# A change to a kernel

A Trainium2 kernel in Tile. Each change is traced through the code before it is run; then its result is given, and at the end why.

## The inputs

From the reference program:

~~~python
kernel_name = 'mk_macaron_d1_jaxref_r4_1d248c'
_drawn_inputs = setup_inputs
def setup_inputs(seed: int=0):
    np.random.seed(seed)
    _w = jnp.asarray
    def _L0_attn_setup():
        import jax, jax.numpy as jnp
        import numpy as np
        import math
        B, S, D = (4, 512, 256)
        H = 16
        HD = D // H
        DL = 64
        LAMBDA_DECAY = 0.01
        key = jax.random.key(seed)
        ks = jax.random.split(key, 8)
        sc = lambda fan_in: 1.0 / math.sqrt(fan_in)
        return {'x': jax.random.normal(ks[0], (B, S, D), dtype=jnp.float32), 'W_q': jax.random.normal(ks[1], (D, D), dtype=jnp.float32) * sc(D), 'W_k': jax.random.normal(ks[2], (D, D), dtype=jnp.float32) * sc(D), 'W_v': jax.random.normal(ks[3], (D, D), dtype=jnp.float32) * sc(D), 'W_o': jax.random.normal(ks[4], (D, D), dtype=jnp.float32) * sc(D), 'W_down_kv': jax.random.normal(ks[5], (D, DL), dtype=jnp.float32) * sc(D), 'W_up_k': jax.random.normal(ks[6], (DL, D), dtype=jnp.float32) * sc(DL), 'W_up_v': jax.random.normal(ks[7], (DL, D), dtype=jnp.float32) * sc(DL)}
    _L0_attn_in = _L0_attn_setup()
    def _L0_ffn_setup():
        import jax, jax.numpy as jnp
        import numpy as np
        EMBED = 256
        NUM_EXPERTS = 8
        TOP_K = 2
        key = jax.random.key(seed)
        ks = jax.random.split(key, 6)
        scale = EMBED ** (-0.5)
        return {'x': jax.random.normal(ks[0], (4, 1024, EMBED), jnp.float32), 'router_w': jax.random.normal(ks[1], (EMBED, NUM_EXPERTS), jnp.float32) * scale, 'router_b': jnp.zeros((NUM_EXPERTS,), jnp.float32), 'we_gate': jax.random.normal(ks[2], (NUM_EXPERTS, EMBED, EMBED), jnp.float32) * scale, 'we_up': jax.random.normal(ks[3], (NUM_EXPERTS, EMBED, EMBED), jnp.float32) * scale, 'we_down': jax.random.normal(ks[4], (NUM_EXPERTS, EMBED, EMBED), jnp.float32) * scale}
    _L0_ffn_in = _L0_ffn_setup()
    _d = {'L0_attn_x': _L0_attn_in['x'], 'L0_attn_W_q': _L0_attn_in['W_q'], 'L0_attn_W_k': _L0_attn_in['W_k'], 'L0_attn_W_v': _L0_attn_in['W_v'], 'L0_attn_W_o': _L0_attn_in['W_o'], 'L0_attn_W_down_kv': _L0_attn_in['W_down_kv'], 'L0_attn_W_up_k': _L0_attn_in['W_up_k'], 'L0_attn_W_up_v': _L0_attn_in['W_up_v'], 'L0_ffn_router_w': _L0_ffn_in['router_w'], 'L0_ffn_router_b': _L0_ffn_in['router_b'], 'L0_ffn_we_gate': _L0_ffn_in['we_gate'], 'L0_ffn_we_up': _L0_ffn_in['we_up'], 'L0_ffn_we_down': _L0_ffn_in['we_down']}
    _x0 = _d['L0_attn_x']
    _d['L0_attn_x'] = jax.random.normal(jax.random.fold_in(jax.random.key(seed), 1), (16, 1024, 256), dtype=_x0.dtype)
    del _x0
    return _d
def setup_inputs(seed=0):
    import zlib
    import numpy as np
    out = dict(_drawn_inputs(seed))
    spreads = {'L0_ffn_router_b': (0.0, 0.1)}
    factors = {}
    for name, (base, spread) in spreads.items():
        noise = np.random.default_rng([zlib.crc32(name.encode()), seed]).standard_normal(out[name].shape)
        drawn = base * np.exp(spread * noise) if base else spread * noise
        out[name] = jnp.asarray(drawn.astype(out[name].dtype))
    for name, factor in factors.items():
        out[name] = (out[name] * factor).astype(out[name].dtype)
    return out
~~~

## The kernel

This version passes the check below. Parts that the changes do not touch are left out, as marked.

~~~python
from collections import deque
from contextlib import ExitStack
import numpy as np
import concourse.bass as bass
import concourse.tile as tile
from concourse import mybir
from concourse.bass import IndirectOffsetOnAxis, ds
F32 = mybir.dt.float32
F32R = mybir.dt.float32r
I32 = mybir.dt.int32
AF = mybir.ActivationFunctionType
ALU = mybir.AluOpType
AX = mybir.AxisListType
PSUM = bass.MemoryType.PSUM
DRAM = bass.MemoryType.DRAM
PE = mybir.EngineType.PE
P = 128
D = 256
E = 8
S = 1024
H = 16
HD = 16
LAM = 0.01
EPS = 1e-5
VW = HD + 1
# ... lines 26 to 42 left out
class InOrder:
    def __init__(self, tc, eng):
        self.tc, self.eng = tc, eng
    def __getattr__(self, nm):
        f = getattr(self.eng, nm)
        def g(*a, **k):
            r = f(*a, **k)
            self.tc.keep_in_program_order(r)
            return r
        return g
def ntiles(ct):
    return (2 * ct) // P + E - 1
class Moe:
    def __init__(self, tc, ctx, ins, chunks, tag, xs, ys):
        self.tc, self.nc, self.ins, self.chunks, self.tag = tc, tc.nc, ins, chunks, tag
        self.xs, self.ys = xs, ys
        self.info = {}
        nc = tc.nc
        self.pe = InOrder(tc, nc.tensor)
        mk = lambda n, b, **k: ctx.enter_context(tc.tile_pool(name=n + tag, bufs=b, **k))
        self.cp = mk("cp", 1)
        self.px = mk("px", 3)
        self.pn = mk("pn", 8)
        self.pr = mk("pr", 2)
        self.p3 = mk("p3", 3)
        self.pc = mk("pc", 2)
        self.ps_t = mk("ps_t", 3, space=PSUM)
        self.ps_g = mk("ps_g", 2, space=PSUM)
        self.ps_y = mk("ps_y", 1, space=PSUM)
        self.ps_r = mk("ps_r", 2, space=PSUM)
        cp = self.cp
        t = tag
        self.ident = cp.tile([P, P], F32, name="ident" + t)
        nc.sync.dma_start(self.ident, ins["c_ident"])
        self.tri = cp.tile([P, P], F32, name="tri" + t)
        nc.sync.dma_start(self.tri, ins["c_tri"])
        self.ones = cp.tile([P, P], F32, name="ones" + t)
        nc.vector.memset(self.ones, 1.0)
        self.rw = cp.tile([P, 2, E], F32, name="rw" + t)
        nc.sync.dma_start(self.rw, ins["L0_ffn_router_w"].rearrange("(k p) e -> p k e", p=P))
        self.rb = cp.tile([P, E], F32, name="rb" + t)
        nc.sync.dma_start(self.rb, ins["L0_ffn_router_b"].unsqueeze(0).to_broadcast([P, E]))
        nt = ins["c_ti"].shape[1] // E
        self.ti = cp.tile([1, nt, E], F32, name="ti" + t)
        nc.sync.dma_start(self.ti.rearrange("p n e -> p (n e)"), ins["c_ti"])
        self.desc = cp.tile([P, E], F32, name="desc" + t)
        for e in range(E):
            nc.vector.memset(self.desc[:, e : e + 1], float(E - e))
        self.mhalf = cp.tile([P, 4], F32, name="mhalf" + t)
        nc.vector.memset(self.mhalf, -0.5)
        self.W1 = cp.tile([P, E, 2, 2, 512], F32R, name="W1" + t)
        self.W2 = cp.tile([P, E, 2, 2, D], F32R, name="W2" + t)
    def load_weights(self):
# ... lines 96 to 100 left out
        for e in range(E):
            wa = self.px.tile([P, 4, D], F32, name="xt" + self.tag)
            for j, nm in enumerate(("L0_ffn_we_gate", "L0_ffn_we_up")):
                nc.scalar.dma_start(
                    wa.rearrange("p (k j) n -> p k j n", j=2)[:, :, j, :], ins[nm][e].rearrange("(k p) n -> p k n", p=P)
                )
            wb = self.px.tile([P, 4, D], F32, name="xt" + self.tag)
            nc.scalar.dma_start(wb[:, 0:2], ins["L0_ffn_we_down"][e].rearrange("(k p) n -> p k n", p=P))
            for src, dst in (
                (wa.rearrange("p (k j) n -> p k (j n)", j=2), self.W1[:, e]),
                (wb[:, 0:2], self.W2[:, e]),
            ):
                nc.scalar.activation(dst[:, 0], src, AF.Copy)
                nc.vector.tensor_tensor(dst[:, 1], src, dst[:, 0].bitcast(F32), ALU.subtract)
            yield
    def n_route(self, c):
        return self.chunks[c][1] // 512 * 6
    def n_scatter(self, c):
        return self.chunks[c][1] // 128
    def n_combine(self, c):
        return self.chunks[c][1] // 512 * 5
    def route(self, c, xin):
        nc, tc = self.nc, self.tc
        c0, ct = self.chunks[c]
        G4 = ct // 512
        G = ct // P
        NT = ntiles(ct)
        t = self.tag
        pr = self.pr
        MG = max(n for _, n in self.chunks) // P
        MNT = ntiles(max(n for _, n in self.chunks))
        lg = pr.tile([P, MG, E], F32, name="lg" + t)[:, :G]
        xns = []
        for g in range(G4):
            r0 = c0 + g * 512
            xt = self.px.tile([P, 4, D], F32, name="xt" + t)
            nc.sync.dma_start(xt, xin[r0 : r0 + 512, :].rearrange("(p a) d -> p a d", a=4))
            st = self.p3.tile([P, 4, 6], F32, name="st" + t)
            mv = self.p3.tile([P, 4, 2], F32, name="mv" + t)
            for a in range(4):
                nc.vector.bn_stats(st[:, a], xt[:, a])
                nc.vector.bn_aggr(mv[:, a], st[:, a])
            rs = self.p3.tile([P, 4], F32, name="rs" + t)
            nc.vector.tensor_scalar(rs, mv[:, :, 1], EPS, None, ALU.add)
            rs2 = self.p3.tile([P, 4], F32, name="rs2" + t)
            nc.gpsimd.tensor_tensor(rs2, rs, self.mhalf, ALU.pow)
            yield
            xn = self.pn.tile([P, 4, D], F32, name="xn" + t)
            xns.append(xn)
            for a in range(4):
                nc.vector.tensor_scalar(xn[:, a], xt[:, a], mv[:, a, 0:1], rs2[:, a : a + 1], ALU.subtract, ALU.mult)
            yield
            for h in range(2):
                tp = self.ps_t.tile([P, 4, P], F32, name="tp" + t)
                for a in range(2):
                    for k in range(2):
                        self.pe.transpose(tp[:, a * 2 + k], xn[:, h * 2 + a, k * P : k * P + P], self.ident)
                xT = self.p3.tile([P, 4, P], F32, name="xT" + t, bufs=2)
                nc.scalar.activation(xT, tp, AF.Copy)
                yield
                lp = self.ps_r.tile([P, 2, E], F32, name="lp" + t, tag="rr" + t)
                for a in range(2):
                    for k in range(2):
                        self.pe.matmul(lp[:, a], xT[:, a * 2 + k], self.rw[:, k], start=(k == 0), stop=(k == 1), skip_group_check=True)
                nc.vector.tensor_tensor(
                    lg[:, g * 4 + h * 2 : g * 4 + h * 2 + 2], lp, self.rb.unsqueeze(1).to_broadcast([P, 2, E]), ALU.add
                )
                yield
        self.info[c] = (lg, xns)
    def slots(self, c):
        nc, tc = self.nc, self.tc
        ct = self.chunks[c][1]
        G = ct // P
        NT = ntiles(ct)
        t = self.tag
        pr = self.pr
        MG = max(n for _, n in self.chunks) // P
        MNT = ntiles(max(n for _, n in self.chunks))
        lg, xns = self.info[c]
        V = nc.vector
        f3 = lambda nm: pr.tile([P, MG, E], F32, name=nm + t, bufs=1)[:, :G]
        f2 = lambda nm, dt=F32, b=1: pr.tile([P, MG], dt, name=nm + t, bufs=b)[:, :G]
        f1 = lambda nm, dt=F32: pr.tile([P, E], dt, name=nm + t, bufs=1)
        bc = lambda ap: ap.unsqueeze(2).to_broadcast([P, G, E])
        bg = lambda ap: ap.unsqueeze(1).to_broadcast([P, G, E])
        oh = []
        ms = []
        src = lg
        for j in range(2):
            m = f2(f"m{j}")
            V.tensor_reduce(m, src, AX.X, ALU.max)
            eq = f3("eq")
            V.tensor_tensor(eq, src, bc(m), ALU.is_equal)
            V.tensor_tensor(eq, eq, bg(self.desc), ALU.mult)
            fm = f2("fm")
            V.tensor_reduce(fm, eq, AX.X, ALU.max)
            o = f3(f"oh{j}")
            V.tensor_tensor(o, eq, bc(fm), ALU.is_equal)
            oh.append(o)
            ms.append(m)
            if j == 0:
                l2 = f3("l2")
                V.scalar_tensor_tensor(l2, o, -3.0e38, lg, ALU.mult, ALU.add)
                src = l2
            yield
        dm = f2("dm")
        V.tensor_tensor(dm, ms[1], ms[0], ALU.subtract)
        ex = f2("ex")
        nc.scalar.activation(ex, dm, AF.Exp)
        den = f2("den")
        V.tensor_scalar(den, ex, 1.0, 2.0, ALU.add, ALU.mult)
        w1 = f2("w1", F32, 3)
        w2 = f2("w2", F32, 3)
        V.reciprocal(w1, den)
        V.tensor_tensor(w2, w1, ex, ALU.mult)
        ohs = f3("ohs")
        V.tensor_tensor(ohs, oh[0], oh[1], ALU.add)
        yield
        pre = self.ps_r.tile([P, MG, E], F32, name="pre" + t, tag="rr" + t)[:, :G]
        self.pe.matmul(pre, self.tri, ohs, start=True, stop=True)
        cnt = self.ps_r.tile([P, MG, E], F32, name="cnt" + t, tag="rr" + t)[:, :G]
        self.pe.matmul(cnt, self.ones, ohs, start=True, stop=True)
        sc = [f3("sc0"), f3("sc1")]
        V.tensor_copy(sc[0], cnt)
# ... lines 225 to 256 left out
        sl = []
# ... lines 258 to 266 left out
        cmp = pr.tile([1, MNT, E], F32, name="cmp" + t, bufs=1)[:, :NT]
        V.tensor_tensor(cmp, self.ti[:, :NT], end[0:1].unsqueeze(1).to_broadcast([1, NT, E]), ALU.is_ge)
        ef = pr.tile([1, MNT], F32, name="ef" + t, bufs=1)[:, :NT]
        V.tensor_reduce(ef, cmp, AX.X, ALU.add)
        ei = pr.tile([1, MNT, 2], I32, name="ei" + t)[:, :NT]
        V.tensor_scalar(ei[:, :, 0], ef, float(E - 1), 2048.0, ALU.min, ALU.mult)
        V.tensor_scalar(ei[:, :, 1], ef, float(E - 1), 1024.0, ALU.min, ALU.mult)
        yield
        self.info[c] = (sl, w1, w2, ei, xns)
    def scatter(self, c):
        nc, tc = self.nc, self.tc
        ct = self.chunks[c][1]
        sl, xns = self.info[c][0], self.info[c][4]
        xs = self.xs[c % 2]
        grp = f"sc{self.tag}{c}"
        first = True
        for g in range(ct // 512):
            for a in range(4):
                for j in range(2):
                    col = g * 4 + a
                    r = nc.gpsimd.indirect_dma_start(
                        out=xs[0 : ntiles(ct) * P, :],
                        out_offset=IndirectOffsetOnAxis(ap=sl[j][:, col : col + 1], axis=0),
                        in_=xns[g][:, a, :],
                        in_offset=None,
                    )
                    if not first:
                        tc.declare_no_dep(r.ins, group=grp, reason="slots are distinct")
                    tc.add_to_no_dep_group(grp, r.ins)
                    first = False
                yield
    def experts(self, c):
        nc = self.nc
        t = self.tag
        _, ct = self.chunks[c]
        NT = ntiles(ct)
        ei = self.info[c][3]
        xs, ys = self.xs[c % 2], self.ys[c % 2]
        st = {}
        xl = {}
        def load(i):
            n = min(2, NT - i)
            x = self.p3.tile([P, 2, D], F32, name="xe" + t, bufs=2)
            nc.sync.dma_start(x[:, :n], xs[i * P : (i + n) * P, :].rearrange("(a p) d -> p a d", p=P))
            for j in range(n):
                xl[i + j] = x[:, j]
        def split(src, nm):
            hi = self.p3.tile([P, 2, P], F32R, name=nm + "h" + t)
            lo = self.p3.tile([P, 2, P], F32R, name=nm + "l" + t)
            nc.scalar.activation(hi, src, AF.Copy)
            nc.vector.tensor_tensor(lo, src, hi.bitcast(F32), ALU.subtract)
            return hi, lo
        def tpx(i):
            tp = self.ps_t.tile([P, 4, P], F32, name="tp" + t)[:, :2]
            x = xl.pop(i)
            for k in range(2):
                self.pe.transpose(tp[:, k], x[:, k * P : k * P + P], self.ident)
            st[i] = [split(tp, "x")]
        def mm(ps, hl, wf, off, n):
            hi, lo = hl
            seq = [(hi, 0, 0), (hi, 0, 1), (hi, 1, 0), (hi, 1, 1), (lo, 0, 0), (lo, 0, 1)]
            for q, (s, w, k) in enumerate(seq):
                self.pe.matmul(
                    ps, s[:, k], wf[:, ds(off + (w * 2 + k) * n, n)], start=(q == 0), stop=(q == 5)
                )
        def gu(i):
            o1 = regs[i, 0]
            ps = self.ps_g.tile([P, 512], F32, name="gu" + t)
            mm(ps, st[i][0], self.W1f, o1, 512)
            sg = self.p3.tile([P, D], F32, name="sg" + t)
            nc.scalar.activation(sg, ps[:, :D], AF.Silu)
            h = self.p3.tile([P, D], F32, name="h" + t)
            nc.vector.tensor_tensor(h, ps[:, D:], sg, ALU.mult)
            st[i].append(h)
        def tph(i):
            tp = self.ps_t.tile([P, 4, P], F32, name="tp" + t)[:, :2]
            for k in range(2):
                self.pe.transpose(tp[:, k], st[i][1][:, k * P : k * P + P], self.ident)
            st[i].append(split(tp, "h"))
        def dn(i):
            o2 = regs[i, 1]
            ps = self.ps_y.tile([P, D], F32, name="yp" + t)
            mm(ps, st[i][2], self.W2f, o2, D)
            y = self.p3.tile([P, D], F32, name="y" + t)
            nc.scalar.activation(y, ps, AF.Copy)
            nc.sync.dma_start(ys[i * P : (i + 1) * P, :], y)
            del st[i]
        load(0)
        load(2)
        regs = {}
        def rl(i):
            for j in range(2):
                regs[i, j] = nc.values_load(
                    ei[0:1, i, j : j + 1], engines=[PE], min_val=0, max_val=7 * (2048, 1024)[j],
                    skip_runtime_bounds_check_because="the expert number is clamped on chip")
        for i in range(-1, NT + 2):
            if i % 2 == 1 and i + 3 < NT:
                load(i + 3)
            if 0 <= i + 1 < NT:
                tpx(i + 1)
                rl(i + 1)
            if 0 <= i - 2 < NT:
                tph(i - 2)
            if 0 <= i < NT:
                gu(i)
            if 0 <= i - 2 < NT:
                dn(i - 2)
            yield
    def combine(self, c, xin, xout):
        nc = self.nc
        t = self.tag
        c0, ct = self.chunks[c]
        sl, w1, w2 = self.info[c][:3]
        ys = self.ys[c % 2]
        for g in range(ct // 512):
            r0 = c0 + g * 512
            xt = self.pc.tile([P, 4, D], F32, name="xc" + t)
            nc.sync.dma_start(xt, xin[r0 : r0 + 512, :].rearrange("(p a) d -> p a d", a=4))
            for a in range(4):
                col = g * 4 + a
                for j, w in enumerate((w1, w2)):
                    yt = self.pc.tile([P, D], F32, name=f"yt{j}" + t, bufs=3)
                    nc.gpsimd.indirect_dma_start(
                        out=yt[:, :], out_offset=None, in_=ys[0 : ntiles(ct) * P, :],
                        in_offset=IndirectOffsetOnAxis(ap=sl[j][:, col : col + 1], axis=0),
                    )
                    nc.vector.scalar_tensor_tensor(xt[:, a], yt, w[:, col : col + 1], xt[:, a], ALU.mult, ALU.add)
                yield
            nc.sync.dma_start(xout[r0 : r0 + 512, :].rearrange("(p a) d -> p a d", a=4), xt)
            yield
def drain(gen):
    for _ in gen:
        pass
def weave(main, n, others):
    done = [0] * len(others)
    for i, _ in enumerate(main):
        f = (i + 1) / n
        for k, (g, m, a, b) in enumerate(others):
            while done[k] < m * min(1.0, (f - a) / (b - a)):
                done[k] += 1
                next(g, None)
    for g, *_ in others:
        drain(g)
def chain(*gens):
    for g in gens:
        yield from g
def moe(tc, ins, xin, xout, chunks, tag, xs, ys, fresh):
    nc = tc.nc
    with ExitStack() as ctx:
        m = Moe(tc, ctx, ins, chunks, tag, xs, ys)
        n = len(chunks)
        def prefill(k, r0, r1):
            for r in range(r0, r1, 512):
                e = min(512, r1 - r) // P
                nc.sync.dma_start(xs[k][r : r + e * P, :].rearrange("(a p) d -> p a d", p=P), z[:, :e])
        rows = [ntiles(x) * P for _, x in chunks]
        r0 = m.route(0, xin)
        next(r0)
        if fresh:
            z = m.pn.tile([P, 4, D], F32, name="xn" + tag)
            nc.vector.memset(z, 0.0)
            prefill(0, 0, rows[0])
        weave(r0, m.n_route(0), [(m.load_weights(), 8, 0.0, 1.0)])
        drain(m.slots(0))
        drain(m.scatter(0))
        if fresh:
            prefill(1, 0, max(rows[1::2]))
            prefill(0, rows[0], max(rows[0::2]))
        for c in range(n):
            NT = ntiles(chunks[c][1]) + 3
            others = []
            if c + 1 < n:
                others.append((chain(m.route(c + 1, xin), m.slots(c + 1)), m.n_route(c + 1) + 14, 0.0, 0.5))
            if c > 0:
                others.append((m.combine(c - 1, xin, xout), m.n_combine(c - 1), 0.0, 0.6))
            if c + 1 < n:
                others.append((chain(iter([0]), m.scatter(c + 1)), m.n_scatter(c + 1), 0.5, 0.95))
            weave(m.experts(c), NT, others)
        drain(m.combine(n - 1, xin, xout))
class Attn:
    def __init__(self, tc, ctx, ins, nb, xin, xout, tag="B"):
        self.tc, self.nc, self.ins, self.nb, self.xin, self.xout = tc, tc.nc, ins, nb, xin, xout
        nc = tc.nc
        self.pe = InOrder(tc, nc.tensor)
        mk = lambda n, b, **k: ctx.enter_context(tc.tile_pool(name=n + tag, bufs=b, **k))
        self.cp = cp = mk("cp", 1)
        self.t1 = mk("t1", 1)
        self.t2 = mk("t2", 2)
        self.pp = mk("pp", 6)
        self.dp = mk("dp", 2, space=DRAM)
        self.ps_s = mk("ps_s", 3, space=PSUM)
        self.ps_o = mk("ps_o", 1, space=PSUM)
        self.ps_m = mk("ps_m", 1, space=PSUM)
        L = lambda n: ins["L0_attn_" + n]
        self.ident = cp.tile([P, P], F32, name="identB")
        nc.sync.dma_start(self.ident, ins["c_ident"])
        self.diag = cp.tile([P, P], F32, name="diagB")
        nc.sync.dma_start(self.diag, ins["c_diag"])
        self.mhalf = cp.tile([P, 2], F32, name="mhalfB")
        nc.vector.memset(self.mhalf, -0.5)
        self.tab = cp.tile([P, 2, S], F32, name="tabB")
        for v in range(2):
            nc.sync.dma_start(self.tab[:, v], ins["c_decay"][1 - v : 2 - v, :].to_broadcast([P, S]))
        def split(dst_h, dst_l, src):
            nc.scalar.activation(dst_h, src, AF.Copy)
            nc.vector.tensor_tensor(dst_l, src, dst_h.bitcast(F32), ALU.subtract)
        def wload(nm, src_ap, shape, scale=None):
            st = self.t1.tile(shape, F32, name="wst", tag="ah")
            nc.sync.dma_start(st, src_ap)
            if scale is not None:
                nc.scalar.mul(st, st, scale)
            hi = cp.tile(shape, F32R, name=nm + "h")
            lo = cp.tile(shape, F32R, name=nm + "l")
            split(hi, lo, st)
            return hi, lo
# ... lines 482 to 485 left out
        for nm in ("W_up_k", "W_up_v"):
            st = self.t1.tile([P, 2, D], F32, name="wst", tag="ah")[:, 0]
            nc.sync.dma_start(st[0:64], L(nm))
            nc.sync.dma_start(st[64:128], L(nm))
            hi = cp.tile([P, D], F32R, name=nm + "h")
            lo = cp.tile([P, D], F32R, name=nm + "l")
            split(hi, lo, st)
            self.up.append((hi, lo))
        wk = self.t1.tile([P, 2, D], F32, name="wst", tag="ah")
        wv = self.t1.tile([P, 2, D], F32, name="wst2", tag="al")
# ... lines 496 to 498 left out
        wkT = self.t1.tile([P, 2, D], F32, name="wst2", tag="al")
        for m in range(2):
            tp = self.ps_m.tile([P, 512], F32, name="m")
# ... lines 502 to 504 left out
        wd = self.t1.tile([P, 2, 2, 64], F32, name="wd", tag="ah")
        for j in range(2):
            nc.sync.dma_start(wd[:, :, j, :], r(L("W_down_kv")))
        hi = cp.tile([P, 2, P], F32R, name="wlh")
        lo = cp.tile([P, 2, P], F32R, name="wll")
        self.wl = (hi, lo)
        for d in range(2):
            tp = self.ps_m.tile([P, 512], F32, name="m")
# ... lines 513 to 515 left out
        self.V = [cp.tile([P, 8, H, VW], F32, name=f"V{i}") for i in range(2)]
        for v in self.V:
            nc.gpsimd.memset(v[:, :, :, HD : HD + 1], 1.0)
        self.Q = [[cp.tile([P, 2, S], F32R, name=f"Q{i}{a}") for a in range(2)] for i in range(2)]
        self.K = [[cp.tile([P, 2, S], F32R, name=f"K{i}{a}") for a in range(4)] for i in range(2)]
# ... lines 521 to 523 left out
        self.O = self.ps_o.tile([P, 512], F32, name="O")
        nc.vector.memset(self.O, 0.0)
        self.st = {}
        self.att = {}
    def prep(self, b):
        nc, ins = self.nc, self.ins
        dq = self.dp.tile([2, H, HD, 2, S], F32, name="dq")
        dk = self.dp.tile([H, 2, HD, 2, S], F32, name="dk")
        self.st[b] = (dq, dk)
        V = self.V[b % 2]
        mm = self.pe.matmul
        for hf in range(2):
            xT = {}
            xh = self.t1.tile([P, 2, 512], F32R, name="xTh")
            xl = self.t1.tile([P, 2, 512], F32R, name="xTl")
            xs = []
            for t2 in range(2):
                T = hf * 4 + t2 * 2
                x = self.t2.tile([P, 2, D], F32, name="xb")
                r0 = b * S + T * P
                nc.sync.dma_start(x, self.xin[r0 : r0 + 256, :].rearrange("(a p) d -> p a d", p=P))
                stt = self.t2.tile([P, 2, 6], F32, name="stt")
                mv = self.t2.tile([P, 2, 2], F32, name="mv")
# ... lines 547 to 549 left out
                rs = self.t2.tile([P, 2], F32, name="rs")
                nc.vector.tensor_scalar(rs, mv[:, :, 1], EPS, None, ALU.add)
                rs2 = self.t2.tile([P, 2], F32, name="rs2")
# ... lines 553 to 555 left out
            for t2 in range(2):
# ... lines 557 to 559 left out
                tp = self.ps_m.tile([P, 512], F32, name="m").rearrange("p (k a c) -> p k a c", k=2, a=2)
# ... lines 561 to 569 left out
            def rows(ps, dst, m):
                ys = []
                for v in range(2):
                    y = self.t2.tile([P, 512], F32, name="yq")
                    nc.vector.tensor_tensor(y, ps, self.tab[:, v if dst is dq else 1 - v, cols], ALU.mult)
                    ys.append(y)
                for v in range(2):
                    z = self.t2.tile([P, 2, 512], F32R, name="yz")
# ... lines 578 to 586 left out
            for m in range(2):
                ps = self.ps_m.tile([P, 512], F32, name="m")
# ... lines 589 to 596 left out
            ps = self.ps_m.tile([P, 512], F32, name="m")
# ... lines 598 to 601 left out
            lat = self.t1.tile([P, 512], F32R, name="lat")
# ... lines 603 to 605 left out
            for m in range(2):
                ps = self.ps_m.tile([P, 512], F32, name="m")
# ... lines 608 to 612 left out
            for t2 in range(2):
                ps = self.ps_m.tile([P, 512], F32, name="m")
# ... lines 615 to 618 left out
                T = hf * 4 + t2 * 2
                nc.vector.tensor_copy(V[:, T : T + 2, :, 0:HD], ps.rearrange("p (a h c) -> p a h c", a=2, h=H))
                yield
    def load(self, b, g):
        nc = self.nc
        dq, dk = self.st[b]
        i = g % 2
        for rep in range(2):
            for a in range(2):
                h = g * 4 + 2 * a
                nc.sync.dma_start(
                    self.Q[i][a][64 * rep : 64 * rep + 64].bitcast(F32).rearrange("p v s -> p (v s)"),
                    dq[:, h : h + 2].rearrange("l h c v s -> l (h c) (v s)"),
                )
            for a in range(4):
                for l in range(2):
                    o = 64 * rep + 32 * l + 16 * (a % 2)
                    nc.sync.dma_start(self.K[i][a][o : o + 16].bitcast(F32), dk[g * 4 + a, rep])
    def s_unit(self, b, g, hf, T):
        nc = self.nc
        c0 = 512 * hf
# ... lines 640 to 642 left out
        for a in range(2):
            sp = self.ps_s.tile([P, 2, 512], F32, name="s")
# ... lines 645 to 653 left out
            pt = self.pp.tile([P, 2, 512], F32, name="p")
# ... lines 655 to 657 left out
    def av_unit(self, b, g, hf, T, pts):
        nc = self.nc
        V = self.V[b % 2]
        for j in range(4):
            self.pe.matmul(
                self.O[32 * j : 32 * j + VW, :], V[:, T, g * 4 + j, :], pts[j // 2][:, j % 2, :],
                start=(T == 0), stop=(T == 7), skip_group_check=True, tile_position=(0, 32 * j),
            )
    def norm(self, b, g, hf):
        nc = self.nc
        osb = self.t2.tile([P, 512], F32, name="osb")
        nc.vector.tensor_copy(osb, self.O)
        if b not in self.att:
            self.att[b] = self.t1.tile([P, 8, D], F32, name="att")
        att = self.att[b]
        def piece():
            tp = self.ps_m.tile([P, 512], F32, name="m")
            for q in range(4):
                self.pe.transpose(tp[:, q * P : q * P + P], osb[:, q * P : q * P + P], self.ident)
            tv = tp.rearrange("p (q h c) -> p q h c", q=4, h=4)
            rc = self.t2.tile([P, 4, 4], F32, name="rc")
            nc.vector.reciprocal(rc, tv[:, :, :, HD])
            nc.vector.tensor_tensor(
                att[:, hf * 4 : hf * 4 + 4, g * 64 : g * 64 + 64].rearrange("p q (h c) -> p q h c", h=4),
                tv[:, :, :, 0:HD], rc.unsqueeze(3).to_broadcast([P, 4, 4, HD]), ALU.mult,
            )
        return piece
    def finish(self, b):
# ... lines 686 to 688 left out
        for t2 in range(4):
            T = t2 * 2
            tp = self.ps_m.tile([P, 512], F32, name="m")
# ... lines 692 to 694 left out
            ah = self.t1.tile([P, 512], F32R, name="ah", tag="ah")
            al = self.t1.tile([P, 512], F32R, name="al", tag="al")
            nc.vector.tensor_copy(ah, tp)
            nc.vector.tensor_tensor(al, tp, ah.bitcast(F32), ALU.subtract)
            xr = self.t2.tile([P, 2, D], F32, name="xr")
# ... lines 700 to 702 left out
            ps = self.ps_m.tile([P, 512], F32, name="m")
# ... lines 704 to 711 left out
    LAG = 2
    def run(self):
        nb = self.nb
        for _ in self.prep(0):
# ... lines 716 to 733 left out
        def av(now):
            b, g, hf, T, pts = pend.popleft()
            self.av_unit(b, g, hf, T, pts)
            if T == 7:
                jobs.append((now + 2, self.norm(b, g, hf)))
                if g == 3 and hf == 1:
                    jobs.append((now + 2, self.finish(b)))
# ... lines 741 to 758 left out
        while step(n + 10):
            pass
def attention(tc, ins, xin, xout, nb):
    with ExitStack() as ctx:
        Attn(tc, ctx, ins, nb, xin, xout).run()
def score_guard(tc, ins, pool):
    nc = tc.nc
    with ExitStack() as c:
        sp = c.enter_context(tc.tile_pool(name="gs", bufs=1))
        pp = c.enter_context(tc.tile_pool(name="gps", bufs=2, space=PSUM))
        L = lambda n: ins["L0_attn_" + n]
        r = lambda ap: ap.rearrange("(k p) n -> p k n", p=P)
        ident = sp.tile([P, P], F32, name="g_id")
        blk = sp.tile([P, P], F32, name="g_blk")
        ones = sp.tile([P, P], F32, name="g_ones")
# ... lines 774 to 777 left out
        for n in ("W_q", "W_k", "W_v"):
            w[n] = sp.tile([P, 2, D], F32, name="g_" + n)
            nc.sync.dma_start(w[n], r(L(n)))
        wd = sp.tile([P, 2, 64], F32, name="g_wd")
        nc.sync.dma_start(wd, r(L("W_down_kv")))
        up = sp.tile([64, 2, D], F32, name="g_up")
# ... lines 784 to 787 left out
        wT = sp.tile([P, 2, D], F32, name="g_wT")
        for m in range(2):
            tp = pp.tile([P, 512], F32, name="gp")
# ... lines 791 to 793 left out
        tp = pp.tile([P, 512], F32, name="gp")
        for m in range(2):
            nc.tensor.matmul(tp[:64, :D], wd[:, m], wT[:, m], start=(m == 0), stop=(m == 1))
        latT = sp.tile([64, D], F32, name="g_latT")
        nc.vector.tensor_copy(latT, tp[:64, :D])
        M = sp.tile([P, 2, 2, D], F32, name="g_M")
        for k in range(2):
            tp = pp.tile([P, 512], F32, name="gp")
            nc.tensor.matmul(tp, latT[:, k * P : k * P + P], up.rearrange("p j n -> p (j n)"), start=True, stop=True)
            nc.vector.tensor_copy(M[:, k].rearrange("p j n -> p (j n)"), tp)
        st = sp.tile([P, 3], F32, name="g_st")
        G = [sp.tile([P, P], F32, name=f"g_G{i}") for i in range(2)]
        for m in range(2):
            ms = slice(m * P, m * P + P)
            for i, a in enumerate((w["W_q"], M[:, :, 0])):
                tp = pp.tile([P, 512], F32, name="gp")
# ... lines 810 to 812 left out
            r1 = sp.tile([P, P], F32, name="g_r1")
            r2 = sp.tile([P, P], F32, name="g_r2")
            for dst, (a, b) in ((r1, (0, 1)), (r2, (1, 0))):
                tp = pp.tile([P, 512], F32, name="gp")
# ... lines 817 to 819 left out
            rs = sp.tile([P, 2], F32, name="g_rs")
            nc.vector.memset(rs, 0.0)
            nc.vector.tensor_reduce(rs[:, 0:1], r1, AX.X, ALU.add)
            tp = pp.tile([P, 512], F32, name="gp")
            nc.tensor.matmul(tp[:, :2], blk, rs, start=True, stop=True)
            nc.vector.tensor_scalar(st[:, m : m + 1], tp[:, 0:1], 250.0, None, ALU.is_le)
        sq = sp.tile([P, 2, D], F32, name="g_sq")
        nc.vector.tensor_tensor(sq, M[:, :, 1], M[:, :, 1], ALU.mult)
        rs = sp.tile([P, 2], F32, name="g_rs")
        nc.vector.memset(rs, 0.0)
        nc.vector.tensor_reduce(rs[:, 0:1], sq.rearrange("p k n -> p (k n)"), AX.X, ALU.add)
        tp = pp.tile([P, 512], F32, name="gp")
        nc.tensor.matmul(tp[:, :2], ones, rs, start=True, stop=True)
        nc.vector.tensor_scalar(st[:, 2:3], tp[:, 0:1], 1.0e10, None, ALU.is_le)
        tp = pp.tile([P, 512], F32, name="gp")
        nc.tensor.matmul(tp[:, :3], ones, st, start=True, stop=True)
        tot = sp.tile([1, 1], F32, name="g_tot")
        nc.vector.tensor_reduce(tot, tp[0:1, :3], AX.X, ALU.add)
        flag = pool.tile([1, 1], I32, name="g_flag")
        nc.vector.tensor_scalar(flag, tot, 3.0 * P - 0.5, None, ALU.is_lt)
    return flag
def general_attention(tc, ins, xin, xout, nb):
    nc = tc.nc
    with ExitStack() as ctx:
        mk = lambda n, b, **k: ctx.enter_context(tc.tile_pool(name=n + "G", bufs=b, **k))
        cp = mk("cp", 1)
        t2 = mk("t2", 2)
        ps = mk("ps", 2, space=PSUM)
        pss = mk("pss", 2, space=PSUM)
        L = lambda n: ins["L0_attn_" + n]
        r = lambda ap: ap.rearrange("(k p) n -> p k n", p=P)
        def ld(nm, shape, src):
            t = cp.tile(shape, F32, name="G_" + nm)
            nc.sync.dma_start(t, src)
            return t
        ident = ld("id", [P, P], ins["c_ident"])
# ... lines 856 to 860 left out
        mhalf = cp.tile([P, 8], F32, name="G_mh")
        nc.vector.memset(mhalf, -0.5)
        nc.vector.tensor_tensor(wk, wk, wv, ALU.add)
        wT = cp.tile([P, 2, D], F32, name="G_wT")
        for m in range(2):
            tp = ps.tile([P, 512], F32, name="gp")
# ... lines 867 to 869 left out
        wl = cp.tile([P, 2, 64], F32, name="G_wl")
        for d in range(2):
            tp = ps.tile([P, 512], F32, name="gp")
# ... lines 873 to 875 left out
        with tc.For_i(0, nb * S, S) as row:
            x = cp.tile([P, 8, D], F32, name="G_x")
            nc.sync.dma_start(x, xin[ds(row, S), :].rearrange("(t p) d -> p t d", p=P))
            xn = cp.tile([P, 8, D], F32, name="G_xn")
            xnT = cp.tile([P, 2, S], F32, name="G_xnT")
            att = cp.tile([P, 8, D], F32, name="G_att")
            st = cp.tile([P, 8, 6], F32, name="G_st")
            mv = cp.tile([P, 8, 2], F32, name="G_mv")
            ve = cp.tile([P, 8], F32, name="G_ve")
            rs = cp.tile([P, 8], F32, name="G_rs")
# ... lines 886 to 890 left out
            for t in range(8):
                nc.vector.tensor_scalar(xn[:, t], x[:, t], mv[:, t, 0:1], rs[:, t : t + 1], ALU.subtract, ALU.mult)
                tp = ps.tile([P, 512], F32, name="gp")
# ... lines 894 to 896 left out
            lat = cp.tile([64, S], F32, name="G_lat")
            for hf in range(2):
                c = slice(hf * 512, hf * 512 + 512)
                tp = ps.tile([P, 512], F32, name="gp")
# ... lines 901 to 903 left out
            with tc.For_i(0, D, HD) as col:
                wq = t2.tile([P, 2, HD], F32, name="G_wq")
                nc.sync.dma_start(wq, r(L("W_q")[:, ds(col, HD)]))
                uk = t2.tile([64, HD], F32, name="G_uk")
                nc.sync.dma_start(uk, L("W_up_k")[:, ds(col, HD)])
                uv = t2.tile([64, HD], F32, name="G_uv")
                nc.sync.dma_start(uv, L("W_up_v")[:, ds(col, HD)])
                q = t2.tile([HD, S], F32, name="G_q")
                k_ = t2.tile([HD, S], F32, name="G_k")
                v = t2.tile([P, 8, HD], F32, name="G_v")
                o = t2.tile([P, 8, HD], F32, name="G_o")
                for hf in range(2):
                    c = slice(hf * 512, hf * 512 + 512)
                    tp = ps.tile([P, 512], F32, name="gp")
# ... lines 918 to 920 left out
                    tp = ps.tile([P, 512], F32, name="gp")
                    nc.tensor.matmul(tp[:HD], uk, lat[:, c], start=True, stop=True)
                    nc.vector.tensor_copy(k_[:, c], tp[:HD])
                for t in range(8):
                    tp = ps.tile([P, 512], F32, name="gp")
                    nc.tensor.matmul(tp[:, :HD], lat[:, t * P : t * P + P], uv, start=True, stop=True)
                    nc.vector.tensor_copy(v[:, t], tp[:, :HD])
                for t in range(8):
                    sc = t2.tile([P, S], F32, name="G_sc")
                    for hf in range(2):
                        c = slice(hf * 512, hf * 512 + 512)
                        tp = pss.tile([P, 512], F32, name="gs")
# ... lines 933 to 935 left out
                    mx = t2.tile([P, 1], F32, name="G_mx")
# ... lines 937 to 939 left out
                    sm = t2.tile([P, 1], F32, name="G_sm")
                    nc.vector.tensor_reduce(sm, sc, AX.X, ALU.add)
                    rc = t2.tile([P, 1], F32, name="G_rc")
                    nc.vector.reciprocal(rc, sm)
                    pt = t2.tile([P, 8, P], F32, name="G_pt")
                    for j in range(2):
                        tp = pss.tile([P, 512], F32, name="gs")
# ... lines 947 to 949 left out
                    op = ps.tile([P, 512], F32, name="gp")
# ... lines 951 to 954 left out
            for t in range(8):
                tp = ps.tile([P, 512], F32, name="gp")
                for k in range(2):
                    nc.tensor.transpose(tp[:, k * P : k * P + P], att[:, t, k * P : k * P + P], ident)
                aT = t2.tile([P, 2, P], F32, name="G_aT")
                nc.vector.tensor_copy(aT.rearrange("p k c -> p (k c)"), tp[:, :D])
                tp = ps.tile([P, 512], F32, name="gp")
# ... lines 962 to 965 left out
CHUNKS = (1024, 2048, 4096, 4096, 3072, 2048)
def spans(sizes):
    out, o = [], 0
    for n in sizes:
        out.append((o, n))
        o += n
    return out
def build(tc, ins, out):
    nc = tc.nc
    nt, nb = out.shape[0], out.shape[0] // S
    with ExitStack() as ctx:
        dp = ctx.enter_context(tc.tile_pool(name="xd", bufs=1, space=DRAM))
        fp = ctx.enter_context(tc.tile_pool(name="fl", bufs=1))
        x1 = dp.tile([nt, D], F32, name="x1")
        x2 = dp.tile([nt, D], F32, name="x2")
        flag = score_guard(tc, ins, fp)
        R = max(ntiles(c) for c in CHUNKS) * P
        xs = [dp.tile([R, D], F32, name=f"xs{i}") for i in range(2)]
        ys = [dp.tile([R, D], F32, name=f"ys{i}") for i in range(2)]
# ... lines 985 to 992 left out
_INS = [
# ... lines 994 to 996 left out
def kernel(**inputs):
# ... lines 998 to 1004 left out
    ins = {
        n: nc.dram_tensor("in_" + n, a.shape, mybir.dt.from_np(a.dtype), kind="ExternalInput").ap()
        for n, a in arrays.items()
    }
    out = nc.dram_tensor("out_x", arrays["L0_attn_x"].shape, F32, kind="ExternalOutput").ap()
# ... lines 1010 to 1014 left out
~~~

## The check

Each version is built for the chip and then run in the instruction-level simulator with its race detector on. The run must end, and the outputs must be finite and agree with the reference within bounds. A version can fail by a data race, a semaphore race, a deadlock, NaN or inf, wrong values, a read of memory that it has not written, or a refusal by the build. The simulator fills memory that was never written with NaN and refuses most reads of bytes that still belong to an earlier tile. Tile gives a tile its slot at its first write; tiles of one tag take their slots in the order in which the code first writes them, while other ready work may be reordered; a deadlock over slots is found when the kernel is built. The race detector takes semaphore waits and drains, with what follows from them, as order. Queue order serves between TensorE's matmuls and transposes, except in the row-tile case below; on another engine it does not order a compute instruction's write after an earlier compute instruction's read, whatever the distance. It also counts as data races, when nothing orders them, two engines on one PSUM bank and 32-partition quadrant, reads included; two matmuls from different row tiles of one tiling mode into one bank and quadrant; and two Pool instructions in which different Q7 cores both read or both write the same 16 partitions, the cores being counted from each operand's start partition. A wait on an engine's compute instruction covers its earlier compute instructions. Most reads of SBUF or PSUM bytes last written under another tensor's name are refused, padding included.

## Change 1, to the kernel above

~~~diff
--- before.py
+++ after.py
@@ -58,13 +58,14 @@
         self.xs, self.ys = xs, ys
         self.info = {}
         nc = tc.nc
-        self.pe = InOrder(tc, nc.tensor)
+        self.pe, self.ve, self.ac, self.gp = (InOrder(tc, e) for e in (nc.tensor, nc.vector, nc.scalar, nc.gpsimd))
         mk = lambda n, b, **k: ctx.enter_context(tc.tile_pool(name=n + tag, bufs=b, **k))
         self.cp = mk("cp", 1)
         self.px = mk("px", 3)
         self.pn = mk("pn", 8)
         self.pr = mk("pr", 2)
         self.p3 = mk("p3", 3)
+        self.p4 = mk("p4", 4)
         self.pc = mk("pc", 2)
         self.ps_t = mk("ps_t", 3, space=PSUM)
         self.ps_g = mk("ps_g", 2, space=PSUM)
@@ -99,74 +100,73 @@
         W2f = self.W2.rearrange("p e h k n -> p (e h k n)")
         self.W1f, self.W2f = W1f, W2f
         for e in range(E):
-            wa = self.px.tile([P, 4, D], F32, name="xt" + self.tag)
+            wa = self.pn.tile([P, 4, D], F32, name="xn" + self.tag)
             for j, nm in enumerate(("L0_ffn_we_gate", "L0_ffn_we_up")):
                 nc.scalar.dma_start(
                     wa.rearrange("p (k j) n -> p k j n", j=2)[:, :, j, :], ins[nm][e].rearrange("(k p) n -> p k n", p=P)
                 )
-            wb = self.px.tile([P, 4, D], F32, name="xt" + self.tag)
+            wb = self.pn.tile([P, 4, D], F32, name="xn" + self.tag)
             nc.scalar.dma_start(wb[:, 0:2], ins["L0_ffn_we_down"][e].rearrange("(k p) n -> p k n", p=P))
             for src, dst in (
                 (wa.rearrange("p (k j) n -> p k (j n)", j=2), self.W1[:, e]),
                 (wb[:, 0:2], self.W2[:, e]),
             ):
-                nc.scalar.activation(dst[:, 0], src, AF.Copy)
-                nc.vector.tensor_tensor(dst[:, 1], src, dst[:, 0].bitcast(F32), ALU.subtract)
+                self.ac.activation(dst[:, 0], src, AF.Copy)
+                self.ve.tensor_tensor(dst[:, 1], src, dst[:, 0].bitcast(F32), ALU.subtract)
             yield
     def n_route(self, c):
-        return self.chunks[c][1] // 512 * 6
+        return self.chunks[c][1] // 256 + 8
     def n_scatter(self, c):
         return self.chunks[c][1] // 128
     def n_combine(self, c):
-        return self.chunks[c][1] // 512 * 5
+        return self.chunks[c][1] // 128 + 3
     def route(self, c, xin):
-        nc, tc = self.nc, self.tc
+        nc = self.nc
         c0, ct = self.chunks[c]
-        G4 = ct // 512
         G = ct // P
-        NT = ntiles(ct)
         t = self.tag
-        pr = self.pr
         MG = max(n for _, n in self.chunks) // P
-        MNT = ntiles(max(n for _, n in self.chunks))
-        lg = pr.tile([P, MG, E], F32, name="lg" + t)[:, :G]
-        xns = []
-        for g in range(G4):
-            r0 = c0 + g * 512
-            xt = self.px.tile([P, 4, D], F32, name="xt" + t)
-            nc.sync.dma_start(xt, xin[r0 : r0 + 512, :].rearrange("(p a) d -> p a d", a=4))
-            st = self.p3.tile([P, 4, 6], F32, name="st" + t)
-            mv = self.p3.tile([P, 4, 2], F32, name="mv" + t)
-            for a in range(4):
-                nc.vector.bn_stats(st[:, a], xt[:, a])
-                nc.vector.bn_aggr(mv[:, a], st[:, a])
-            rs = self.p3.tile([P, 4], F32, name="rs" + t)
-            nc.vector.tensor_scalar(rs, mv[:, :, 1], EPS, None, ALU.add)
-            rs2 = self.p3.tile([P, 4], F32, name="rs2" + t)
-            nc.gpsimd.tensor_tensor(rs2, rs, self.mhalf, ALU.pow)
-            yield
-            xn = self.pn.tile([P, 4, D], F32, name="xn" + t)
-            xns.append(xn)
-            for a in range(4):
-                nc.vector.tensor_scalar(xn[:, a], xt[:, a], mv[:, a, 0:1], rs2[:, a : a + 1], ALU.subtract, ALU.mult)
-            yield
-            for h in range(2):
-                tp = self.ps_t.tile([P, 4, P], F32, name="tp" + t)
-                for a in range(2):
-                    for k in range(2):
-                        self.pe.transpose(tp[:, a * 2 + k], xn[:, h * 2 + a, k * P : k * P + P], self.ident)
-                xT = self.p3.tile([P, 4, P], F32, name="xT" + t, bufs=2)
-                nc.scalar.activation(xT, tp, AF.Copy)
-                yield
-                lp = self.ps_r.tile([P, 2, E], F32, name="lp" + t, tag="rr" + t)
-                for a in range(2):
-                    for k in range(2):
-                        self.pe.matmul(lp[:, a], xT[:, a * 2 + k], self.rw[:, k], start=(k == 0), stop=(k == 1), skip_group_check=True)
-                nc.vector.tensor_tensor(
-                    lg[:, g * 4 + h * 2 : g * 4 + h * 2 + 2], lp, self.rb.unsqueeze(1).to_broadcast([P, 2, E]), ALU.add
-                )
-                yield
+        lg = self.pr.tile([P, MG, E], F32, name="lg" + t)[:, :G]
+        xts, xns, mvs, rss, xTs = {}, [], {}, {}, {}
+        def load(u):
+            if u % 2 == 0:
+                r0 = c0 + u * 256
+                xts[u // 2] = self.px.tile([P, 4, D], F32, name="xt" + t)
+                nc.sync.dma_start(xts[u // 2], xin[r0 : r0 + 512, :].rearrange("(p a) d -> p a d", a=4))
+        def stats(u):
+            st = self.p3.tile([P, 2, 6], F32, name="st" + t)
+            mv = self.p4.tile([P, 2, 2], F32, name="mv" + t)
+            for a in range(2):
+                self.ve.bn_stats(st[:, a], xts[u // 2][:, (u % 2) * 2 + a])
+                self.ve.bn_aggr(mv[:, a], st[:, a])
+            ve = self.p4.tile([P, 2], F32, name="ve" + t)
+            self.ve.tensor_scalar(ve, mv[:, :, 1], EPS, None, ALU.add)
+            rs = self.p4.tile([P, 2], F32, name="rs" + t)
+            self.gp.tensor_tensor(rs, ve, self.mhalf[:, :2], ALU.pow)
+            mvs[u], rss[u] = mv, rs
+        def norm(u):
+            if u % 2 == 0:
+                xns.append(self.pn.tile([P, 4, D], F32, name="xn" + t))
+            mv, rs = mvs.pop(u), rss.pop(u)
+            for a in range(2):
+                i = (u % 2) * 2 + a
+                self.ve.tensor_scalar(xns[-1][:, i], xts[u // 2][:, i], mv[:, a, 0:1], rs[:, a : a + 1], ALU.subtract, ALU.mult)
+        def trans(u):
+            tp = self.ps_t.tile([P, 4, P], F32, name="tp" + t)
+            for a in range(2):
+                for k in range(2):
+                    self.pe.transpose(tp[:, a * 2 + k], xns[u // 2][:, (u % 2) * 2 + a, k * P : k * P + P], self.ident)
+            xTs[u] = self.p3.tile([P, 4, P], F32, name="xT" + t, bufs=2)
+            self.ac.activation(xTs[u], tp, AF.Copy)
+        def logits(u):
+            xT = xTs.pop(u)
+            lp = self.ps_r.tile([P, 2, E], F32, name="lp" + t, tag="rr" + t)
+            for a in range(2):
+                for k in range(2):
+                    self.pe.matmul(lp[:, a], xT[:, a * 2 + k], self.rw[:, k], start=(k == 0), stop=(k == 1), skip_group_check=True)
+            self.ve.tensor_tensor(lg[:, u * 2 : u * 2 + 2], lp, self.rb.unsqueeze(1).to_broadcast([P, 2, E]), ALU.add)
         self.info[c] = (lg, xns)
+        yield from pipe(ct // 256, [(load, 0), (stats, 2), (norm, 4), (trans, 5), (logits, 6)])
     def slots(self, c):
         nc, tc = self.nc, self.tc
         ct = self.chunks[c][1]
@@ -177,7 +177,7 @@
         MG = max(n for _, n in self.chunks) // P
         MNT = ntiles(max(n for _, n in self.chunks))
         lg, xns = self.info[c]
-        V = nc.vector
+        V = self.ve
         f3 = lambda nm: pr.tile([P, MG, E], F32, name=nm + t, bufs=1)[:, :G]
         f2 = lambda nm, dt=F32, b=1: pr.tile([P, MG], dt, name=nm + t, bufs=b)[:, :G]
         f1 = lambda nm, dt=F32: pr.tile([P, E], dt, name=nm + t, bufs=1)
@@ -206,7 +206,7 @@
         dm = f2("dm")
         V.tensor_tensor(dm, ms[1], ms[0], ALU.subtract)
         ex = f2("ex")
-        nc.scalar.activation(ex, dm, AF.Exp)
+        self.ac.activation(ex, dm, AF.Exp)
         den = f2("den")
         V.tensor_scalar(den, ex, 1.0, 2.0, ALU.add, ALU.mult)
         w1 = f2("w1", F32, 3)
@@ -313,8 +313,8 @@
         def split(src, nm):
             hi = self.p3.tile([P, 2, P], F32R, name=nm + "h" + t)
             lo = self.p3.tile([P, 2, P], F32R, name=nm + "l" + t)
-            nc.scalar.activation(hi, src, AF.Copy)
-            nc.vector.tensor_tensor(lo, src, hi.bitcast(F32), ALU.subtract)
+            self.ac.activation(hi, src, AF.Copy)
+            self.ve.tensor_tensor(lo, src, hi.bitcast(F32), ALU.subtract)
             return hi, lo
         def tpx(i):
             tp = self.ps_t.tile([P, 4, P], F32, name="tp" + t)[:, :2]
@@ -334,9 +334,9 @@
             ps = self.ps_g.tile([P, 512], F32, name="gu" + t)
             mm(ps, st[i][0], self.W1f, o1, 512)
             sg = self.p3.tile([P, D], F32, name="sg" + t)
-            nc.scalar.activation(sg, ps[:, :D], AF.Silu)
+            self.ac.activation(sg, ps[:, :D], AF.Silu)
             h = self.p3.tile([P, D], F32, name="h" + t)
-            nc.vector.tensor_tensor(h, ps[:, D:], sg, ALU.mult)
+            self.ve.tensor_tensor(h, ps[:, D:], sg, ALU.mult)
             st[i].append(h)
         def tph(i):
             tp = self.ps_t.tile([P, 4, P], F32, name="tp" + t)[:, :2]
@@ -348,7 +348,7 @@
             ps = self.ps_y.tile([P, D], F32, name="yp" + t)
             mm(ps, st[i][2], self.W2f, o2, D)
             y = self.p3.tile([P, D], F32, name="y" + t)
-            nc.scalar.activation(y, ps, AF.Copy)
+            self.ac.activation(y, ps, AF.Copy)
             nc.sync.dma_start(ys[i * P : (i + 1) * P, :], y)
             del st[i]
         load(0)
@@ -378,22 +378,32 @@
         c0, ct = self.chunks[c]
         sl, w1, w2 = self.info[c][:3]
         ys = self.ys[c % 2]
-        for g in range(ct // 512):
-            r0 = c0 + g * 512
-            xt = self.pc.tile([P, 4, D], F32, name="xc" + t)
-            nc.sync.dma_start(xt, xin[r0 : r0 + 512, :].rearrange("(p a) d -> p a d", a=4))
-            for a in range(4):
-                col = g * 4 + a
-                for j, w in enumerate((w1, w2)):
-                    yt = self.pc.tile([P, D], F32, name=f"yt{j}" + t, bufs=3)
-                    nc.gpsimd.indirect_dma_start(
-                        out=yt[:, :], out_offset=None, in_=ys[0 : ntiles(ct) * P, :],
-                        in_offset=IndirectOffsetOnAxis(ap=sl[j][:, col : col + 1], axis=0),
-                    )
-                    nc.vector.scalar_tensor_tensor(xt[:, a], yt, w[:, col : col + 1], xt[:, a], ALU.mult, ALU.add)
-                yield
-            nc.sync.dma_start(xout[r0 : r0 + 512, :].rearrange("(p a) d -> p a d", a=4), xt)
-            yield
+        xts, yts = {}, {}
+        def gather(n):
+            if n % 4 == 0:
+                r0 = c0 + n * P
+                xts[n // 4] = self.pc.tile([P, 4, D], F32, name="xc" + t)
+                nc.sync.dma_start(xts[n // 4], xin[r0 : r0 + 512, :].rearrange("(p a) d -> p a d", a=4))
+            for j in range(2):
+                yts[n, j] = self.pc.tile([P, D], F32, name=f"yt{j}" + t, bufs=4)
+                self.gp.indirect_dma_start(
+                    out=yts[n, j][:, :], out_offset=None, in_=ys[0 : ntiles(ct) * P, :],
+                    in_offset=IndirectOffsetOnAxis(ap=sl[j][:, n : n + 1], axis=0),
+                )
+        def add(n):
+            xt = xts[n // 4]
+            for j, w in enumerate((w1, w2)):
+                self.ve.scalar_tensor_tensor(xt[:, n % 4], yts.pop((n, j)), w[:, n : n + 1], xt[:, n % 4], ALU.mult, ALU.add)
+            if n % 4 == 3:
+                r0 = c0 + (n - 3) * P
+                nc.sync.dma_start(xout[r0 : r0 + 512, :].rearrange("(p a) d -> p a d", a=4), xt)
+        yield from pipe(ct // P, [(gather, 0), (add, 3)])
+def pipe(n, stages):
+    for i in range(n + stages[-1][1]):
+        for f, lag in reversed(stages):
+            if 0 <= i - lag < n:
+                f(i - lag)
+        yield
 def drain(gen):
     for _ in gen:
         pass
@@ -436,11 +446,11 @@
             NT = ntiles(chunks[c][1]) + 3
             others = []
             if c + 1 < n:
-                others.append((chain(m.route(c + 1, xin), m.slots(c + 1)), m.n_route(c + 1) + 14, 0.0, 0.5))
+                others.append((chain(m.route(c + 1, xin), m.slots(c + 1)), m.n_route(c + 1) + 14, 0.0, 0.35))
             if c > 0:
-                others.append((m.combine(c - 1, xin, xout), m.n_combine(c - 1), 0.0, 0.6))
+                others.append((m.combine(c - 1, xin, xout), m.n_combine(c - 1), 0.0, 0.55))
             if c + 1 < n:
-                others.append((chain(iter([0]), m.scatter(c + 1)), m.n_scatter(c + 1), 0.5, 0.95))
+                others.append((chain(iter([0]), m.scatter(c + 1)), m.n_scatter(c + 1), 0.38, 0.93))
             weave(m.experts(c), NT, others)
         drain(m.combine(n - 1, xin, xout))
 class Attn:
~~~

### Trace

1. Hunks in order.
   - `__init__`: `self.ve, self.ac, self.gp` wrap vector, scalar and gpsimd in `InOrder`; new SBUF pool `p4`, 4 buffers.
   - `load_weights`: staging moves from `px` tag "xt" (3) to `pn` tag "xn" (8); the split ops go in order.
   - `n_route`, `n_combine`: new counts.
   - `route`: rewritten as five stages over units of 256 rows; tags xt, xn, st, mv, ve, rs, tp, xT, rr, lg.
   - `slots`, `split`, `gu`, `dn`: in-order wrappers.
   - `combine`: gather and add, 3 steps apart; yt buffers 3 to 4.
   - `pipe`: new helper.
   - `moe`: weave windows 0.35, 0.55 and 0.38..0.93.

2. `__init__`. The generator unpacks into four names. `InOrder.__getattr__` calls the engine method and passes its result to `keep_in_program_order`, as for `pe`. Does a forced order on four engines close a cycle? Every data edge and every forced edge runs from earlier to later code. The remaining edge is a slot wait: the first write of a tile waits for the release of an older one. A cycle therefore needs a tile first written while all slots of its tag have accessors still to come in code order. Most tags are counted for that below.

3. `pipe`. At step i the stages run in reverse order, f(i-lag). For chunk 0, ct=1024, n=4, last lag 6: steps 0..9, 10 yields. Step 0: load(0). Step 2: stats(0), load(2). Step 4: norm(0), stats(2); load(4) is out of range. Step 5: trans(0), norm(1), stats(3). Step 6: logits(0), trans(1), norm(2). Step 9: logits(3). Every unit passes every stage.

4. xt, 3 buffers. Pair p is loaded at step 2p and last read by norm(2p+1) at step 2p+5. At step 2p+4 the live ones are p, p+1 and p+2. At 2p+6 pair p+3 is loaded, and p finished one step earlier. Three at most, so three slots suffice.

5. mv, ve, rs, 4 buffers each. stats(u) writes at u+2 and norm(u) reads at u+4. At step i norm(i-4) precedes stats(i-2), so only units i-3 and i-2 remain live afterwards. st is used up inside stats. The pow has [P,2] operands throughout: rs, ve, `self.mhalf[:, :2]`, all SBUF, all starting at partition 0, each Q7 core on its own 16 partitions. mhalf is memset in `__init__`.

6. xn. `xns.append` happens at even u; `xns[-1]` at odd u is the same tile, and trans(u) reads `xns[u // 2]` one step later. Columns: (u%2)*2+a covers 0..3. lg columns u*2..u*2+2 cover 0..G-1, as the old g*4+h*2 did. `info[c]` is set before the pipe, and the xns list it holds fills later; slots runs after route in the chain.

7. Does the weight staging starve xn, 8 slots? First writes: z, then weight pairs interleaved with xn0 (step 4) and xn1 (step 6). z lives until the prefills after scatter(0); xn0 and xn1 until scatter(0). That holds 3 slots, leaving 5 for wa and wb, of which two per expert are live in code order. The release of each pair depends on its scalar copy and vector subtract, earlier in code than the next pair. For a 4096 chunk route needs 8 xn tiles; scatter(c) was emitted in the previous weave, so all of the older tiles have only earlier readers. Exactly 8 fit.

8. wb writes only `wb[:, 0:2]`, and only that half is read. wa is filled by two DMAs, j=0 and 1. No stale half is touched.

9. tp, 3 banks; lp, 2 banks; ps_g 2, ps_y 1: eight banks, as before. trans writes tp and the Copy reads it at once. xT, 2 buffers: logits(i-6) reads before trans(i-5) writes, so two are enough. The lp matmuls run two start groups in one bank, one after the other: the second start clears bits, not data, and the first group has already ended. The Trainium skill's PSUM page says data stays when bits are cleared.

10. Chunk 0 weave: one `next(r0)` is taken before, 9 remain, n=12. At i=8, f=0.75, 6 of 8 experts are loaded; the closing drain loads the other two. `W1f` and `W2f` are set by the first `next`, long before experts.

11. Does scatter(c+1) start before `info` has its five fields? route yields ct/256+6; the call count is ct/256+8+14, leaving 16 for slots, where the old exact 6 per 512 left 14. At any f above 0.38 the first entry of `others` has already had all its calls in that same step. slots's full yield count is not printed, yet its budget only grew. That closes it.

12. Experts under order. At step i: tpx(i+1), tph(i-2), gu(i), dn(i-2). xh/xl (3): written at i, last read by gu at i+1. h (3): gu(i) writes after tph(i-2) read h(i-2). hh/hl, sg and y are consumed in the same step. xe (2): load(4) at i=1 comes after tpx(0) and tpx(1); the repeated load(2) at i=-1 replaces a tile nobody reads. No tag overfills.

13. Combine. yt (4): add(i-3) precedes gather(i), so i-2, i-1 and i are live: three. xc (2): group g is loaded at 4g, stored at 4g+6; group g+2 is loaded at 4g+8. Last trip of ct=4096: n=32, steps 0..34, add(31) stores rows c0+28*128 onward; yields 35 equal n_combine. Each yt is written wholly by its gather before add reads it, and `w[:, n:n+1]` and `sl[j][:, n:n+1]` match the old col.

14. Lifetimes across chunks: during weave c, slots(c+1) writes w1 and w2 while combine(c-1) still reads its own; three buffers hold c-1, c and c+1. ei has 2, for c and c+1. sl's buffers are in unseen lines. Its concurrent chunks are the same three as before. ys[(c-1)%2] is not written by experts(c); xs[(c+1)%2] is read only by experts(c-1), already emitted.

15. slots: single-buffered f3 tiles such as eq are rewritten at j=1 after oh0 was formed at j=0; code order serves them. lg has 2 buffers for route(c+1).

16. Space per partition. W1 65536, W2 32768, px 12288, pn 32768, xc 8192, yt 8192, xT and xe 8192, xh/xl/hh/hl 12288, sg/h/y 9216: 189440. cp about 3968, small p3 and p4 tiles 576, visible pr tiles (lg, seven f3, cmp, ef, ei, f2s, w1, w2) 14464: 208448, against about 212992. Growth is 2048 from yt; st shrank and rs2, mv and rs left p3, offsetting p4. sl and lines 225 to 266 are unseen, so the total cannot be finished; some 4.5 KB remains for them.

17. Weighing: no slot cycle, stale read or index fault appears. The riskiest new access is norm's in-order write to xn, sharing eight slots with the weights and z; it closes because scatter(c) is emitted before route(c+1). The remaining doubt is SBUF space. The forecast is a pass.

Verdict before the run: it passes the check (chance of passing: 80 in 100).

### Result

The version passed the check.

## Why change 1 passed

A near version deadlocked:

~~~text
DeadlockException: Deadlock detected!
Tile xtA_259 (needed by I-260, InstDMACopy from kernel.py::109) is waiting for a slot of tag 'xtA' (without tag= or offset=, a tile's tag is its name) of pool 'pxA' (bufs=3); all of that tag's slots are held by xtA_235, xtA_254, xtA_256.
Tile xcA_4413 (needed by I-4414, InstDMACopy from kernel.py::386) is waiting for a slot of tag 'xcA' (without tag= or offset=, a tile's tag is its name) of pool 'pcA' (bufs=2); all of that tag's slots are held by xcA_1979, xcA_2750.
If the tiles on a line above must be live at the same time, raise bufs= for their tag or give some of them another tag.
  line 1020, in kernel: with tile.TileContext(nc) as tc:
~~~

From that version to this one:

~~~diff
--- before.py
+++ after.py
@@ -101,10 +101,10 @@
         self.W1f, self.W2f = W1f, W2f
         for e in range(E):
-            wa = self.px.tile([P, 4, D], F32, name="xt" + self.tag)
+            wa = self.pn.tile([P, 4, D], F32, name="xn" + self.tag)
             for j, nm in enumerate(("L0_ffn_we_gate", "L0_ffn_we_up")):
                 nc.scalar.dma_start(
                     wa.rearrange("p (k j) n -> p k j n", j=2)[:, :, j, :], ins[nm][e].rearrange("(k p) n -> p k n", p=P)
                 )
-            wb = self.px.tile([P, 4, D], F32, name="xt" + self.tag)
+            wb = self.pn.tile([P, 4, D], F32, name="xn" + self.tag)
             nc.scalar.dma_start(wb[:, 0:2], ins["L0_ffn_we_down"][e].rearrange("(k p) n -> p k n", p=P))
             for src, dst in (
@@ -167,5 +167,5 @@
             self.ve.tensor_tensor(lg[:, u * 2 : u * 2 + 2], lp, self.rb.unsqueeze(1).to_broadcast([P, 2, E]), ALU.add)
         self.info[c] = (lg, xns)
-        yield from pipe(ct // 256, [(load, 0), (stats, 3), (norm, 5), (trans, 6), (logits, 7)])
+        yield from pipe(ct // 256, [(load, 0), (stats, 2), (norm, 4), (trans, 5), (logits, 6)])
     def slots(self, c):
         nc, tc = self.nc, self.tc
@@ -285,5 +285,5 @@
                 for j in range(2):
                     col = g * 4 + a
-                    r = self.gp.indirect_dma_start(
+                    r = nc.gpsimd.indirect_dma_start(
                         out=xs[0 : ntiles(ct) * P, :],
                         out_offset=IndirectOffsetOnAxis(ap=sl[j][:, col : col + 1], axis=0),
~~~

The easiest place to break is weight staging beside the pipelined route, now that `self.ac` and `self.ve` keep program order. In the new route two `xt` tiles are live early: pair 0 until norm(1), pair 1 from load(2). A wa and a wb of the same tag make four against `bufs=3`.

The near version did that. Its ids fit: xtA_254 has one DMA before xtA_256, xtA_256 has two (wa), and I-260 is wb's load. xtA_235 is likely pair 0, xtA_254 pair 1. wb waits for a slot whose holders are read only later in code. Likely wa cannot free its slot either, because its ordered activation stands after wb's `nc.scalar.dma_start`; the message does not print that edge. The `xcA_4413` line is likely a consequence.

`wa = self.pn.tile([P, 4, D], F32, name="xn" + self.tag)`, and the same for wb, prevent it. `pn` holds at most z, two xn, wa and wb here, five of eight, and `px` keeps three for the route. The rule comes from the message: live tiles of one tag must fit its `bufs`.

The kernel before the change also staged in `px`; its route held only one `xt` before the next load, so 1 + 2 fitted, and its splits were unordered.

On a chip. No chip run of this version is shown, and a pass in the simulator leaves that open.

The trace in hindsight. The forecast was right. Step 7 decided it: z, xn0 and xn1 leave five of eight slots for wa and wb, with step 4 giving the route its three `xt` slots.

Step 14 is false in "read only by experts(c-1)": experts(c+1) reads `xs[(c+1)%2]` too, after scatter(c+1) fills it. The conclusion stands.

The other counts hold on recount: 10 yields, 16 left for slots, 35 combine steps, 208448 bytes. Step 16's cp figure rests on the size of `c_ti`, which is not printed, and its total leaves out the unseen pr tiles; steps 11 and 14 rest on left-out slots lines. The result settles that space suffices and that no slot cycle remains at build. Step 2's edges did not spell out that an ordered activation may also follow a scalar DMA.

To carry over. When engines are put in program order and a loop becomes a pipeline, count for each tag every tile live at each first write, including tiles that another generator woven in takes from the same tag.
